# A change to a kernel

A Trainium2 kernel in raw Bass. Each change is traced through the code before it is run; then its result is given, and at the end why.

## The inputs

The reference program's inputs, by name, type and shape:

~~~text
x: float32 [8192, 64]
adj: int32 [8192, 8192]
L0_gnn_W: float32 [2, 64, 64]
L0_gnn_lin_w: float32 [2, 128, 32]
L0_gnn_lin_b: float32 [2, 32]
L0_gnn_attn: float32 [2, 32, 1]
L0_gnn_mlp_w: float32 [192, 64]
L0_gnn_mlp_b: float32 [64]
L1_gnn_weight: float32 [128, 64]
L1_gnn_bias: float32 [64]
~~~

## The kernel

This version passes the check below. Parts that the changes do not touch are left out, as marked.

~~~python
import concourse.bass as bass
from concourse import mybir
from contextlib import ExitStack
FP32 = mybir.dt.float32
BF16 = mybir.dt.bfloat16
FP16 = mybir.dt.float16
FP8 = mybir.dt.float8e4
I32 = mybir.dt.int32
U32 = mybir.dt.uint32
U8 = mybir.dt.uint8
I8 = mybir.dt.int8
ALU = mybir.AluOpType
# ... lines 13 to 15 left out
P = 128
N = 8192
C = 64
CE = C + 1
HID = 32
T = N // P
# ... lines 22 to 24 left out
CHJ = 1024
NCH = N // CHJ
QC = CHJ // 256
TC = CHJ // P
RG1 = 512
IT1 = RG1 // P
NG1 = N // RG1
RG2 = 1024
IT2 = RG2 // P
NG2 = N // RG2
CB = CHJ * RG1 // P
WC = 3 * CE
ONE = 0x38383838
FSC = 4096.0
class Chain:
    def __init__(self, eng, sem, base=0):
        self.eng, self.sem, self.base, self.k = eng, sem, base, 0
    def step(self, ins):
        self.k += 1
        ins.then_inc(self.sem, 1)
        wait_apart(self.eng, self.sem, self.base + self.k)
def wait_apart(eng, sem, value):
    eng.wait_ge(sem, value)
    eng.nop(nofuse=True)
def prime(eng, *sems, by=1):
    for sem in sems:
        eng.sem_inc(sem, by)
def wait_primed(eng, sem, value):
    wait_apart(eng, sem, value + 1)
def gnn_program(nc, x, adj, w, lin_w, lin_b, attn, mlp_w, mlp_b, w1, bias1, out):
    ctx = ExitStack()
    with ctx:
        def sb(name, shape, dt):
            return ctx.enter_context(nc.sbuf_tensor(name, shape, dt))
        def sem(name):
            return ctx.enter_context(nc.semaphore(name))
        codes_d = nc.dram_tensor("codes_d", (NG1, NCH, P, CB), U8).ap()
        h0_d = nc.dram_tensor("h0_d", (P, T * C), FP32).ap()
        xres_d = nc.dram_tensor("xres_d", (P, T * C), FP32).ap()
        urow = sb("urow", [P, N], FP32)
        wsplit = sb("wsplit", [P, T, 2 * WC], BF16)
        hw = sb("hw", [P, T, CE], FP32)
# ... lines 67 to 69 left out
        expv = sb("expv", [P, T, 2], FP32)
        meanw = sb("meanw", [P, CE], FP32)
        sm = sb("sm", [P, 8 * T], FP32)
        rsum = sb("rsum", [P, IT2, 2, CE], FP32)
        pa = sb("pa", [P, IT2, CE], FP32)
        pb = sb("pb", [P, IT2, CE], FP32)
# ... lines 76 to 91 left out
        b1b = sb("b1b", [P, C], FP32)
        region = sb("region", [P, 80 * 1024], U8)
        def at(off, n, dt):
            return region[:, off:off + n].bitcast(dt)
        KB = 1024
        bank = [ctx.enter_context(nc.psum_tensor(f"bank{i}", [P, 512], FP32)) for i in range(8)]
        ht = at(0, 32 * KB, FP32)[0:C, :]
        xr = at(32 * KB, 16 * KB, FP32).rearrange("p (t c) -> p t c", c=C)
        h0 = at(48 * KB, 16 * KB, FP32).rearrange("p (t c) -> p t c", c=C)
        tmp = at(64 * KB, 16 * KB, FP32)
# ... lines 102 to 110 left out
        def layer_norm(dve, act, name, dst):
            s_c, s_cen, s_sq, s_rv, s_sd, s_h = (sem(f"{name}_{x}") for x in
# ... lines 113 to 117 left out
            def on_vector(dve):
# ... lines 119 to 121 left out
                nc.vector.tensor_tensor(cen, xr, bc(mean), ALU.subtract).then_inc(s_cen, 1)
# ... lines 123 to 135 left out
        x_in = sem("x_loaded")
        wts = sem("weights_loaded")
        const = sem("constants_made")
        la_p, la_s, wa_p, wa_s = sem("lin_attn_product"), sem("lin_attn_copied"), sem("w_attn_product"), sem("w_attn_copied")
        lbs, h0_st, prep = sem("bias_spread"), sem("h0_stored"), sem("x_bias_chain")
        ln0_v, ln0_s, ln0_done = layer_norm(None, None, "ln0", hw[:, :, 0:C])
        NW = 16
        with nc.Block() as block:
            @block.sync
            def _(sp):
                sp.dma_start(pairs(xr), x_v).then_inc(x_in, 16)
                sp.dma_start(waug[:, 0:2, 0:C], w.rearrange("l c o -> c l o")).then_inc(wts, 16)
                sp.dma_start(waug[:, :, C + 2:], mlp_w.rearrange("(l c) o -> c l o", c=C)).then_inc(wts, 16)
                sp.dma_start(w1s[:, :], w1).then_inc(wts, 16)
                for l in range(2):
                    sp.dma_start(wt[:, l, :], w[l].rearrange("c o -> o c"), allow_slow_non_contiguous=True).then_inc(wts, 16)
                    sp.dma_start(lwt[:, l, :], lin_w[l].rearrange("c h -> h c"), allow_slow_non_contiguous=True).then_inc(wts, 16)
                sp.dma_start(att[:, :], attn.rearrange("l h o -> h (l o)"), allow_slow_non_contiguous=True).then_inc(wts, 16)
                sp.dma_start(lb[:, :], lin_b.rearrange("l h -> h l"), allow_slow_non_contiguous=True).then_inc(wts, 16)
                sp.dma_start(mlpb[:, :], mlp_b.partition_broadcast(P)).then_inc(wts, 16)
# ... lines 156 to 162 stand in the diff
                nc.gpsimd.memset(identf[:, :], 0.0).then_inc(const, 1)
                nc.gpsimd.memset(zeros[:, :], 0.0).then_inc(const, 1)
                nc.gpsimd.memset(onesf[:, :], 1.0).then_inc(const, 1)
                pool.wait_ge(const, 3)
                nc.gpsimd.affine_select(out=identf[:, :], in_=identf[:, :], compare_op=ALU.not_equal, fill=1.0,
                                        base=0, pattern=[[-1, P]], channel_multiplier=1).then_inc(const, 1)
                pool.wait_ge(const, 4)
                nc.gpsimd.tensor_copy(identb[:, :], identf[:, :]).then_inc(const, 1)
            @block.scalar
            def _(act):
# ... lines 173 to 182 stand in the diff
                nc.vector.tensor_copy(la[:, :, :], bank[0][0:C, 0:4].rearrange("p (l k) -> p l k", k=2)).then_inc(la_s, 1)
                dve.wait_ge(wa_p, 1)
                ch = Chain(dve, wa_s)
                ch.step(nc.vector.tensor_copy(waug[:, 0:2, C:C + 2], bank[1][0:C, 0:4].rearrange("p (l k) -> p l k", k=2)))
                ch.step(nc.vector.tensor_copy(cb[:, :], bank[2][:, 0:2]))
                ch.step(nc.vector.tensor_copy(wub[:, :, :], waug[:, 0:2, C + 1:C + 2].to_broadcast([C, 2, P])))
            @block.tensor
            def _(pe):
                pe.wait_ge(wts, NWT)
                for l in range(2):
                    for k in range(2):
                        last = nc.tensor.matmul(bank[0][0:C, 2 * l + k:2 * l + k + 1],
                                                lwt[:, l, C * (1 - k):C * (2 - k)], att[:, l:l + 1], start=True, stop=True)
                last.then_inc(la_p, 1)
                pe.wait_ge(la_s, 1)
                for l in range(2):
                    nc.tensor.matmul(bank[1][0:C, 2 * l:2 * l + 2], wt[:, l, :], la[:, l, :], start=True, stop=True)
                pe.wait_ge(lbs, 1)
                for l in range(2):
                    last = nc.tensor.matmul(bank[2][:, l:l + 1], lbb[:, l, :], att[:, l:l + 1], start=True, stop=True)
                last.then_inc(wa_p, 1)
        def boundary(l):
            s = lambda n: sem(f"b{l}_{n}")
            loaded, negp, expd, h_ready = s("loaded"), s("neg_part"), s("exp_done"), s("h_ready")
            vch, htp, hte = s("vchain"), s("h_transposed"), s("h_copied")
# ... lines 208 to 215 stand in the diff
            if not gat:
                ln_v, ln_s, ln_done = layer_norm(None, None, "ln1", nx[:, :, C:2 * C])
            minp = lambda k: tmp[:, (k % 2) * 512:(k % 2 + 1) * 512].rearrange("p (t c) -> p t c", c=C)
            expo = lambda k: tmp[:, 1024 + (k % 2) * 512:1024 + (k % 2 + 1) * 512].rearrange("p (t c) -> p t c", c=C)
            vmax, vmall = sm[:, 6 * T:6 * T + 1], sm[:, 6 * T + 1:6 * T + 2]
# ... lines 221 to 249 stand in the diff
                        if k >= 2:
                            pe.wait_ge(hte, k - 1)
                        if l > 0:
                            pe.wait_ge(h_ready, k // 2 + 1)
                        for i in range(4):
                            last = nc.tensor.transpose(bank[k % 2][0:C, i * P:(i + 1) * P], hw[:, 4 * k + i, 0:C], identf[:, :])
                        last.then_inc(htp, 1)
                    transposes(0)
                    for k in range(NB):
# ... lines 259 to 261 left out
                        if k >= 2:
                            pe.wait_ge(out_v2, k - 1)
# ... lines 264 to 267 left out
                        for i in range(4):
# ... lines 269 to 273 left out
                            last = nc.tensor.matmul(bank[6 + k % 2][:, i * C:(i + 1) * C], lhs, waug[:, l, C + 2:],
                                                    start=True, stop=True)
                        last.then_inc(prod, 1)
                    if gat:
                        pe.wait_ge(col, 1)
                        nc.tensor.matmul(bank[0][:, 0:CE], onesf[:, :], meanw[:, :], start=True, stop=True).then_inc(colp, 1)
                @block.scalar
                def _(act):
                    def exp_part(k):
                        if l > 0:
# ... lines 284 to 289 stand in the diff
                        if gat:
                            act.wait_ge(prod, k + 1)
                            nc.scalar.activation(urow[:, 512 * k:512 * (k + 1)], bank[2 + k % 2][:, :], ACT.Identity,
                                                 bias=cb[:, l:l + 1])
                            pw = bank[4 + k % 2][:, 0:4 * (C + 2)].rearrange("p (t c) -> p t c", c=C + 2)
                            nc.scalar.activation(hw[:, 4 * k:4 * k + 4, 0:C], pw[:, :, 0:C], ACT.Copy)
                            nc.scalar.activation(vu[:, 4 * k:4 * k + 4, :], pw[:, :, C:C + 2], ACT.Copy).then_inc(out_a, 1)
                    if gat:
                        act.wait_ge(ea, 1)
                        nc.scalar.activation(rowf[:, :, :], rowf[:, :, :], ACT.Exp)
                        nc.scalar.activation(expv[:, :, :], expv[:, :, :], ACT.Exp).then_inc(eb, 1)
# ... lines 301 to 303 left out
                def _(dve):
                    ch = Chain(dve, vch)
                    def rows_finish_a(k):
                        ts = slice(8 * k, 8 * k + 8)
# ... lines 308 to 310 left out
                        nc.vector.tensor_scalar(minp(k), hw[:, ts, 0:C], 0.0, None, ALU.min).then_inc(negp, 1)
                    def rows_finish_b(k):
                        ts = slice(8 * k, 8 * k + 8)
# ... lines 314 to 316 left out
                        nc.vector.scalar_tensor_tensor(hw[:, ts, 0:C], h0[:, ts, :], ALPHA, hw[:, ts, 0:C],
                                                       ALU.mult, ALU.add).then_inc(h_ready, 1)
# ... lines 319 to 329 left out
                    for k in range(NB):
# ... lines 331 to 337 left out
                        nc.vector.tensor_tensor(xr[:, 4 * k:4 * k + 4, :], xr[:, 4 * k:4 * k + 4, :],
                                                bank[6 + k % 2][:, 0:4 * C].rearrange("p (t c) -> p t c", c=C),
                                                ALU.add).then_inc(out_v2, 1)
                    dve.wait_ge(out_v2, NB)
                    if gat:
                        dve.wait_ge(out_a, NB)
# ... lines 344 to 346 left out
                        nc.vector.tensor_reduce(meanw[:, :], hw[:, :, :].rearrange("p t c -> p c t"), AX.X, ALU.add).then_inc(col, 1)
# ... lines 348 to 352 left out
                        ch.step(nc.vector.tensor_scalar(zt, vu[:, :, 1], cv, None, ALU.add))
                        ch.step(nc.vector.tensor_scalar(z2, zt, ALPHA, None, ALU.mult))
                        ch.step(nc.vector.tensor_tensor(mx, zt, z2, ALU.max))
                        ch.step(nc.vector.scalar_tensor_tensor(rowf[:, :, 0], zt, SHIFT, mx, ALU.subtract, ALU.subtract))
                        nc.vector.tensor_tensor(rowf[:, :, 1], z2, mx, ALU.subtract).then_inc(ea, 1)
# ... lines 358 to 364 stand in the diff
                        big = ht_all[:, 0:T * C].rearrange("p (t c) -> p t c", c=C)
                        ch.step(nc.vector.tensor_scalar(big, nx[:, :, C:2 * C], FSC, None, ALU.mult))
# ... lines 367 to 380 stand in the diff
            hwt = hw[:, bass.ds(g * nt, nt), :]
            f = rowf[:, bass.ds(g * nt, nt), :]
            a, b = pa[:, 0:nt, :], pb[:, 0:nt, :]
            ch.step(nc.gpsimd.tensor_tensor(a, rsum[:, 0:nt, 0, :], f[:, :, 0:1].to_broadcast([P, nt, CE]), ALU.mult))
            ch.step(nc.gpsimd.tensor_tensor(b, rsum[:, 0:nt, 1, :], f[:, :, 1:2].to_broadcast([P, nt, CE]), ALU.mult))
# ... lines 386 to 389 left out
            nc.gpsimd.tensor_tensor(hwt, a, b, ALU.add).then_inc(used, 1)
        def masks(dve, m8, s8, on, off, on_ready, off_ready, base):
            nc.vector.scalar_tensor_tensor(on, s8, ONE, m8, ALU.bitwise_and, ALU.bitwise_and).then_inc(on_ready, 1)
            wait_primed(dve, on_ready, base + 1)
            nc.vector.scalar_tensor_tensor(off, m8, ONE, on, ALU.bitwise_and, ALU.bitwise_xor).then_inc(off_ready, 1)
        def columns(buf, n_gh, it):
            v = buf.bitcast(FP8).rearrange("k (g q i b) -> k g q b i", g=n_gh, q=QC, b=2)
            gh, r = it // IT1, it % IT1
            q, b = r // 2, r % 2
            return [v[:, gh, t // 2, t % 2, 256 * q:256 * (q + 1)].rearrange("k (p b) -> k b p", b=2)[:, b, :]
                    for t in range(TC)]
        def first_layer():
            s = lambda n: sem(f"f_{n}")
            two = lambda n: [sem(f"f_{n}{i}") for i in range(2)]
            adj_in, coded, tp_done = two("adj_loaded"), two("coded"), two("codes_transposed")
            sgn, on_r, off_r, used = s("signs"), two("on_ready"), two("off_ready"), two("masks_used")
# ... lines 406 to 411 stand in the diff
            sbuf_ = [at(56 * KB + i * 4 * KB, 4 * KB, I8) for i in range(2)]
            onb = [at(64 * KB + i * 4 * KB, 4 * KB, U8) for i in range(2)]
            offb = [at(72 * KB + i * 4 * KB, 4 * KB, U8) for i in range(2)]
            adj_v = adj.rearrange("(g t p) j -> g p t j", t=IT1, p=P)
            H = NCH // 2
            acc = bank[0:4]
            with nc.Block() as block:
                @block.sync
                def _(sp):
                    with sp.Fori(0, NG1) as g:
                        for c in range(NCH):
                            wait_primed(sp, coded[c % 2], g * H + c // 2)
                            sp.dma_start(adjb[c % 2], adj_v[g, :, :, c * CHJ:(c + 1) * CHJ]).then_inc(adj_in[c % 2], 16)
                @block.scalar
                def _(act):
                    prime(act, *m_st, by=16)
                    with act.Fori(0, NG1) as g:
                        for c in range(NCH):
                            wait_primed(act, on_r[c % 2], g * H + c // 2)
                            sv = sbuf_[c % 2].rearrange("k (q i b) -> k q b i", q=QC, b=2)
                            for t in range(TC):
                                last = nc.scalar.activation(sv[:, t // 2, t % 2, :], urow[:, bass.ds(g * RG1, RG1)], ACT.Sign,
                                                            bias=negv[:, c * TC + t:c * TC + t + 1], scale=-1.0)
                            last.then_inc(sgn, 1)
                            for h in range(2):
                                wait_primed(act, out_of[2 * (c % 2) + h], g * H + c // 2 + 1)
                            act.dma_start(codes_d[g, c], mbuf[c % 4]).then_inc(m_st[c % 4], 16)
                    for i in range(4):
                        act.wait_ge(m_st[i], 16 * (1 + NG1 * NCH // 4))
                @block.vector
                def _(dve):
                    prime(dve, *coded, *on_r, *off_r, *out_of, acc_out)
                    def convert(g, c):
                        wait_apart(dve, adj_in[c % 2], (g * H + c // 2 + 1) * 16)
# ... lines 446 to 453 stand in the diff
                                wait_primed(dve, tp_done[c % 2], (g * H + c // 2) * 2 + h + 1)
                                nc.vector.tensor_copy(mbuf[c % 4].bitcast(U32)[:, 512 * h:512 * (h + 1)],
                                                      bank[4 + b][:, :].bitcast(U32)).then_inc(out_of[b], 1)
                            for h in range(2):
                                wait_primed(dve, out_of[2 * (c % 2) + h], g * H + c // 2 + 1)
                            wait_apart(dve, sgn, g * NCH + c + 1)
                            wait_primed(dve, used[c % 2], (g * H + c // 2) * IT1)
# ... lines 461 to 464 left out
                        wait_primed(dve, joined, g)
                        for it in range(IT1):
                            wait_primed(dve, used[1], (g * H + H - 1) * IT1 + it + 1)
                            nc.vector.tensor_reduce(rsum[:, it, :, :], acc[it][:, 0:2 * WC].rearrange(
# ... lines 469 to 480 stand in the diff
                @block.tensor
                def _(pe):
                    prime(pe, *tp_done, *used)
                    def transposes(g, c):
                        wait_primed(pe, coded[c % 2], g * H + c // 2 + 1)
                        cv = code[c % 2].bitcast(BF16).rearrange("p (t q k) -> p t q k", t=IT1, q=QC)
                        for h in range(2):
                            b = 2 * (c % 2) + h
                            wait_primed(pe, out_of[b], g * H + c // 2)
                            tp = bank[4 + b][:, :].bitcast(BF16)
                            for q in range(2):
                                for t in range(IT1):
                                    last = nc.tensor.transpose(tp[:, q * 512 + t * P:q * 512 + (t + 1) * P],
                                                               cv[:, t, 2 * h + q, :], identb[:, :])
                            last.then_inc(tp_done[c % 2], 1)
                    def group(g, last):
# ... lines 497 to 502 stand in the diff
                            for it in range(IT1):
                                if c == 0:
                                    nc.tensor.matmul(acc[it][:, 0:2 * WC], identb[:, :], zeros[:, 0:2 * WC], start=True, stop=False,
                                                     skip_group_check=True)
                                on_c, off_c = columns(onb[c % 2], 1, it), columns(offb[c % 2], 1, it)
                                for t in range(TC):
                                    nc.tensor.matmul(acc[it][:, 0:WC], on_c[t], wsplit[:, c * TC + t, 0:WC], start=False,
                                                     stop=False, skip_group_check=True)
                                    end = nc.tensor.matmul(acc[it][:, WC:2 * WC], off_c[t], wsplit[:, c * TC + t, WC:2 * WC], start=False,
                                                           stop=(c == NCH - 1 and t == TC - 1), skip_group_check=True)
                                end.then_inc(used[c % 2], 1)
                    transposes(0, 0)
                    with pe.Fori(0, NG1 - 1) as g:
                        group(g, False)
                    group(NG1 - 1, True)
        def later_layer():
            s = lambda n: sem(f"s_{n}")
# ... lines 520 to 525 stand in the diff
            H = NCH // 2
            GH = IT2 // IT1
            with nc.Block() as block:
                @block.sync
                def _(sp):
                    with sp.Fori(0, NG2) as g:
                        for c in range(NCH):
                            wait_primed(sp, off_r[c % 2], g * H + c // 2)
                            sp.dma_start(mbuf[c % 2].rearrange("p (a x) -> p a x", a=GH),
                                         codes_d[bass.ds(g * GH, GH), c].rearrange("a p x -> p a x")).then_inc(m_in[c % 2], 16)
                @block.scalar
                def _(act):
                    with act.Fori(0, NG2) as g:
                        for c in range(NCH):
                            wait_primed(act, on_r[c % 2], g * H + c // 2)
                            sv = sbuf_[c % 2].rearrange("k (a q i b) -> k q b a i", a=GH, q=QC, b=2)
                            for t in range(TC):
                                last = nc.scalar.activation(sv[:, t // 2, t % 2, :, :],
                                                            urow[:, bass.ds(g * RG2, RG2)].rearrange("p (a i) -> p a i", a=GH),
                                                            ACT.Sign, bias=negv[:, c * TC + t:c * TC + t + 1], scale=-1.0)
                            last.then_inc(sgn, 1)
# ... lines 547 to 567 stand in the diff
                        rows_join(pool, nc, g, IT2, None, joined, pch)
                @block.tensor
                def _(pe):
# ... lines 571 to 576 stand in the diff
                                    wait_primed(pe, acc_out[it], g)
                                    nc.tensor.matmul(bank[it][:, 0:2 * WC], identb[:, :], zeros[:, 0:2 * WC], start=True, stop=False,
                                                     skip_group_check=True)
                                on_c, off_c = columns(onb[c % 2], GH, it), columns(offb[c % 2], GH, it)
                                for t in range(TC):
                                    nc.tensor.matmul(bank[it][:, 0:WC], on_c[t], wsplit[:, c * TC + t, 0:WC], start=False,
                                                     stop=False, skip_group_check=True)
                                    end = nc.tensor.matmul(bank[it][:, WC:2 * WC], off_c[t], wsplit[:, c * TC + t, WC:2 * WC], start=False,
                                                           stop=(c == NCH - 1 and t == TC - 1), skip_group_check=True)
# ... lines 586 to 597 stand in the diff
                @block.sync
# ... lines 599 to 623 stand in the diff
                            nc.vector.reciprocal(nonb[:, 0:nt], av[:, :, 2 * C])
                            ch.step(nc.vector.tensor_reduce(pa[:, 0:nt, 0:C], av[:, :, 0:2 * C].rearrange(
                                "p t (j c) -> p t c j", j=2), AX.X, ALU.add))
                            nc.vector.scalar_tensor_tensor(dst, pa[:, 0:nt, 0:C], 1.0 / FSC,
# ... lines 628 to 650 stand in the diff
            NB = 16
            nt = [at(i * 2 * KB, 2 * KB, FP32) for i in range(2)]
            with nc.Block() as block:
                @block.tensor
                def _(pe):
                    def transposes(k):
                        if k >= 2:
                            pe.wait_ge(cp, k - 1)
                        for i in range(4):
                            last = nc.tensor.transpose(bank[k % 2][:, i * P:(i + 1) * P], nx[:, 4 * k + i, :], identf[:, :])
                        last.then_inc(tp, 1)
                    transposes(0)
                    for k in range(NB):
                        if k + 1 < NB:
                            transposes(k + 1)
                        pe.wait_ge(cp, k + 1)
                        if k >= 2:
                            pe.wait_ge(ad, k - 1)
                        for i in range(4):
                            last = nc.tensor.matmul(bank[2 + k % 2][:, i * C:(i + 1) * C], nt[k % 2][:, i * P:(i + 1) * P], w1s[:, :],
                                                    start=True, stop=True)
                        last.then_inc(pr, 1)
                @block.scalar
                def _(act):
                    for k in range(NB):
                        act.wait_ge(tp, k + 1)
                        if k >= 2:
                            act.wait_ge(pr, k - 1)
                        nc.scalar.activation(nt[k % 2], bank[k % 2][:, :], ACT.Copy).then_inc(cp, 1)
                @block.vector
                def _(dve):
                    for k in range(NB):
                        dve.wait_ge(pr, k + 1)
                        nc.vector.tensor_tensor(xr[:, 4 * k:4 * k + 4, :], xr[:, 4 * k:4 * k + 4, :],
                                                bank[2 + k % 2][:, 0:4 * C].rearrange("p (t c) -> p t c", c=C),
                                                ALU.add).then_inc(ad, 1)
                @block.sync
                def _(sp):
                    for k in range(4):
                        sp.wait_ge(ad, 4 * k + 4)
                        sp.dma_start(out_v[:, 8 * k:8 * k + 8, :], pairs(xr)[:, 8 * k:8 * k + 8, :]).then_inc(st, 16)
                    sp.wait_ge(st, 64)
# ... lines 693 to 716 left out
~~~

## The check

Each version is built for the chip and then run in the instruction-level simulator with its race detector on. The run must end, and the outputs must be finite and agree with the reference within bounds. A version can fail by a data race, a semaphore race, a deadlock, NaN or inf, wrong values, a read of memory that it has not written, or a refusal by the build. The simulator fills memory that was never written with NaN and refuses most reads of bytes that still belong to an earlier tile. The race detector takes semaphore waits and drains, with what follows from them, as order. Queue order serves between TensorE's matmuls and transposes, except in the row-tile case below; on another engine it does not order a compute instruction's write after an earlier compute instruction's read, whatever the distance. It also counts as data races, when nothing orders them, two engines on one PSUM bank and 32-partition quadrant, reads included; two matmuls from different row tiles of one tiling mode into one bank and quadrant; and two Pool instructions in which different Q7 cores both read or both write the same 16 partitions, the cores being counted from each operand's start partition. A wait on an engine's compute instruction covers its earlier compute instructions. Most reads of SBUF or PSUM bytes last written under another tensor's name are refused, padding included.

## Change 1, to the kernel above

~~~diff
--- before.py
+++ after.py
@@ -156,7 +156,6 @@
                 sp.dma_start(b1b[:, :], bias1.partition_broadcast(P)).then_inc(wts, 16)
                 sp.wait_ge(ln0_done, 1)
                 sp.dma_start(h0_d.rearrange("p (t c) -> p t c", c=C), hw[:, :, 0:C]).then_inc(h0_st, 16)
-                sp.wait_ge(h0_st, 16)
             NWT = 16 * 11
             @block.gpsimd
             def _(pool):
@@ -173,10 +172,10 @@
                 ln0_s(act)
             @block.vector
             def _(dve):
+                dve.wait_ge(x_in, 16)
+                ln0_v(dve)
                 dve.wait_ge(wts, NWT)
                 nc.vector.tensor_copy(lbb[:, :, :], lb[:, :].unsqueeze(2).to_broadcast([HID, 2, P])).then_inc(lbs, 1)
-                dve.wait_ge(x_in, 16)
-                ln0_v(dve)
                 dve.wait_ge(ln0_done, 1)
                 nc.vector.tensor_tensor(xr, xr, mlpb[:, :].unsqueeze(1).to_broadcast([P, T, C]), ALU.add).then_inc(prep, 1)
                 dve.wait_ge(la_p, 1)
@@ -208,8 +207,7 @@
             prod, out_a, out_v2 = s("products"), s("taken_by_scalar"), s("taken_by_vector")
             vm, vall, col, colp, mean_ok = s("v_max_part"), s("v_max"), s("col_sum"), s("col_product"), s("mean_ready")
             ea, eb = s("exp_args"), s("exps")
-            wdone, pch, stored = s("w_split"), s("pool_chain"), s("stored")
-            ones = s("ones_set")
+            stored = s("stored")
             NB = 16
             HB = 8
             gat = l < 2
@@ -221,29 +219,19 @@
             cv = sm[:, 6 * T + 2:6 * T + 3]
             rden = sm[:, 5 * T:6 * T]
             ht_all = at(0, 32 * KB, FP32)
-            def split(ch, eng, s):
-                base = s * 2 * KB
-                for k in range(8):
-                    ts = slice(8 * k, 8 * k + 8)
-                    full = tmp[:, base:base + 8 * CE].rearrange("p (t c) -> p t c", c=CE)
-                    rest = tmp[:, base + KB:base + KB + 8 * CE].rearrange("p (t c) -> p t c", c=CE)
-                    part = [wsplit[:, ts, s * WC + j * CE:s * WC + (j + 1) * CE] for j in range(3)]
-                    ch.step(eng.tensor_tensor(full, hw[:, ts, :],
-                                              expv[:, ts, s:s + 1].to_broadcast([P, 8, CE]), ALU.mult))
-                    ch.step(eng.tensor_copy(part[0], full))
-                    ch.step(eng.tensor_tensor(rest, full, part[0], ALU.subtract))
-                    ch.step(eng.tensor_copy(part[1], rest))
-                    ch.step(eng.tensor_tensor(part[2], rest, part[1], ALU.subtract))
             with nc.Block() as block:
                 @block.sync
                 def _(sp):
                     if l > 0:
+                        sp.wait_ge(h0_st, 16)
                         sp.dma_start(h0, h0_d.rearrange("p (t c) -> p t c", c=C)).then_inc(loaded, 16)
                         sp.dma_start(xr, xres_d.rearrange("p (t c) -> p t c", c=C)).then_inc(loaded, 16)
                     if gat:
-                        sp.wait_ge(out_v2, NB)
-                        sp.dma_start(xres_d.rearrange("p (t c) -> p t c", c=C), xr).then_inc(stored, 16)
-                        sp.wait_ge(stored, 16)
+                        for k in range(4):
+                            ts = slice(16 * k, 16 * k + 16)
+                            sp.wait_ge(out_v2, 4 * (k + 1))
+                            sp.dma_start(xres_d.rearrange("p (t c) -> p t c", c=C)[:, ts, :], xr[:, ts, :]).then_inc(stored, 16)
+                        sp.wait_ge(stored, 64)
                 @block.tensor
                 def _(pe):
                     def transposes(k):
@@ -284,6 +272,8 @@
                             act.wait_ge(negp, k + 1)
                             nc.scalar.activation(expo(k), minp(k), ACT.Exp).then_inc(expd, 1)
                     exp_part(0)
+                    if l == 0:
+                        act.wait_ge(h0_st, 16)
                     for k in range(NB):
                         if k % 2 == 0 and k // 2 + 1 < HB:
                             exp_part(k // 2 + 1)
@@ -358,7 +348,6 @@
                         dve.wait_ge(colp, 1)
                         ch.step(nc.vector.tensor_scalar(meanw[:, :], bank[0][:, 0:CE], 1.0 / N, None, ALU.mult))
                         dve.wait_ge(eb, 1)
-                        split(Chain(dve, wdone), nc.vector, 0)
                     else:
                         ln_v(dve)
                         dve.wait_ge(ln_done, 1)
@@ -367,14 +356,26 @@
                         ch.step(nc.vector.tensor_copy(wf16[:, :, 0:C], big))
                         ch.step(nc.vector.tensor_tensor(wf16[:, :, C:2 * C], big, wf16[:, :, 0:C], ALU.subtract))
                         ch.step(nc.vector.memset(wf16[:, :, 2 * C:2 * C + 1], 1.0))
-                        ch.step(nc.vector.tensor_tensor(xr, xr, b1b[:, :].unsqueeze(1).to_broadcast([P, T, C]), ALU.add))
                 @block.gpsimd
                 def _(pool):
                     if gat:
                         pool.wait_ge(vm, 1)
                         nc.gpsimd.partition_all_reduce(vmall, vmax, P, RMAX).then_inc(vall, 1)
-                        pool.wait_ge(eb, 1)
-                        split(Chain(pool, pch), nc.gpsimd, 1)
+        SPLIT = 5
+        def split(ch, eng, s, c, full, rest):
+            ts = slice(TC * c, TC * (c + 1))
+            part = [wsplit[:, ts, s * WC + j * CE:s * WC + (j + 1) * CE] for j in range(3)]
+            ch.step(eng.tensor_tensor(full, hw[:, ts, :], expv[:, ts, s:s + 1].to_broadcast([P, TC, CE]), ALU.mult))
+            ch.step(eng.tensor_copy(part[0], full))
+            ch.step(eng.tensor_tensor(rest, full, part[0], ALU.subtract))
+            ch.step(eng.tensor_copy(part[1], rest))
+            ch.step(eng.tensor_tensor(part[2], rest, part[1], ALU.subtract))
+        def split_on(ch, c):
+            flat = rsum[:, :, :, :].rearrange("p t s c -> p (t s c)")
+            split(ch, nc.vector, 0, c, flat[:, 0:TC * CE].rearrange("p (t c) -> p t c", c=CE),
+                  flat[:, TC * CE:2 * TC * CE].rearrange("p (t c) -> p t c", c=CE))
+        def split_off(ch, c):
+            split(ch, nc.gpsimd, 1, c, pa[:, :, :], pb[:, :, :])
         def rows_join(pool, nc, g, nt, ready, used, psem):
             STEPS = 5
             ch = Chain(pool, psem, g * STEPS)
@@ -406,6 +407,7 @@
             out_of = [s(f"copied_bank{i}") for i in range(4)]
             m_st = [s(f"codes_stored{i}") for i in range(4)]
             acc_out, joined, pch = s("sums_taken"), s("rows_joined"), s("pool_chain")
+            w_on, w_off = s("on_side_split"), s("off_side_split")
             adjb = [at(i * 16 * KB, 16 * KB, I32).rearrange("p (t j) -> p t j", t=IT1) for i in range(2)]
             code = [at(32 * KB + i * 4 * KB, 4 * KB, FP8) for i in range(2)]
             mbuf = [at(40 * KB + i * 4 * KB, 4 * KB, U8) for i in range(4)]
@@ -446,8 +448,11 @@
                         wait_primed(dve, tp_done[c % 2], (g * H + c // 2) * 2)
                         nc.vector.tensor_scalar(code[c % 2], adjb[c % 2].rearrange("p t j -> p (t j)"), 0.0, 1.5,
                                                 ALU.max, ALU.min, saturate=False).then_inc(coded[c % 2], 1)
-                    def group(g, last):
-                        for c in range(NCH):
+                    ws = Chain(dve, w_on)
+                    def group(g, first=False, last=False):
+                        for c in range(NCH):
+                            if first:
+                                split_on(ws, c)
                             wait_apart(dve, m_st[c % 4], (g * 2 + c // 4 + 1) * 16)
                             for h in range(2):
                                 b = 2 * (c % 2) + h
@@ -469,12 +474,16 @@
                                 "p (s j c) -> p s c j", s=2, j=3), AX.X, ALU.add).then_inc(acc_out, 1)
                     convert(0, 0)
                     convert(0, 1)
-                    with dve.Fori(0, NG1 - 1) as g:
-                        group(g, False)
-                    group(NG1 - 1, True)
+                    group(0, first=True)
+                    with dve.Fori(1, NG1 - 1) as g:
+                        group(g)
+                    group(NG1 - 1, last=True)
                 @block.gpsimd
                 def _(pool):
                     prime(pool, joined)
+                    ws = Chain(pool, w_off)
+                    for c in range(NCH):
+                        split_off(ws, c)
                     with pool.Fori(0, NG1) as g:
                         wait_primed(pool, acc_out, (g + 1) * IT1)
                         rows_join(pool, nc, g, IT1, acc_out, joined, pch)
@@ -497,6 +506,8 @@
                         for c in range(NCH):
                             if not (last and c + 1 >= NCH):
                                 transposes(g, c + 1)
+                            pe.wait_ge(w_on, SPLIT * (c + 1))
+                            pe.wait_ge(w_off, SPLIT * (c + 1))
                             wait_primed(pe, off_r[c % 2], g * H + c // 2 + 1)
                             if c == 0:
                                 wait_primed(pe, acc_out, g * IT1)
@@ -520,6 +531,7 @@
             two = lambda n: [sem(f"s_{n}{i}") for i in range(2)]
             m_in, on_r, off_r, used = two("codes_loaded"), two("on_ready"), two("off_ready"), two("masks_used")
             sgn, joined, pch = s("signs"), s("rows_joined"), s("pool_chain")
+            w_on, w_off = s("on_side_split"), s("off_side_split")
             acc_out = [s(f"sums_taken{i}") for i in range(IT2)]
             mbuf, sbuf_, onb, offb = ([at((8 * i + 16 * k) * KB, 8 * KB, dt) for i in range(2)]
                                       for k, dt in enumerate((U8, I8, U8, U8)))
@@ -547,21 +559,38 @@
                 @block.vector
                 def _(dve):
                     prime(dve, *on_r, *off_r, *acc_out)
-                    with dve.Fori(0, NG2) as g:
-                        for c in range(NCH):
-                            wait_apart(dve, m_in[c % 2], (g * H + c // 2 + 1) * 16)
-                            wait_apart(dve, sgn, g * NCH + c + 1)
-                            wait_primed(dve, used[c % 2], (g * H + c // 2) * IT2)
-                            masks(dve, mbuf[c % 2].bitcast(U32), sbuf_[c % 2].bitcast(U32), onb[c % 2].bitcast(U32),
-                                  offb[c % 2].bitcast(U32), on_r[c % 2], off_r[c % 2], g * H + c // 2)
+                    ws = Chain(dve, w_on)
+                    def chunk(g, c):
+                        n = g * H + c // 2
+                        wait_apart(dve, m_in[c % 2], (n + 1) * 16)
+                        wait_apart(dve, sgn, g * NCH + c + 1)
+                        wait_primed(dve, used[c % 2], n * IT2)
+                        masks(dve, mbuf[c % 2].bitcast(U32), sbuf_[c % 2].bitcast(U32), onb[c % 2].bitcast(U32),
+                              offb[c % 2].bitcast(U32), on_r[c % 2], off_r[c % 2], n)
+                    def group(g, first=False, last=False):
+                        for c in range(1, NCH):
+                            if first:
+                                split_on(ws, c)
+                            chunk(g, c)
+                        if not last:
+                            chunk(g, NCH)
                         wait_primed(dve, joined, g)
                         for it in range(IT2):
                             wait_primed(dve, used[1], (g * H + H - 1) * IT2 + it + 1)
                             nc.vector.tensor_reduce(rsum[:, it, :, :], bank[it][:, 0:2 * WC].rearrange(
                                 "p (s j c) -> p s c j", s=2, j=3), AX.X, ALU.add).then_inc(acc_out[it], 1)
+                    split_on(ws, 0)
+                    chunk(0, 0)
+                    group(0, first=True)
+                    with dve.Fori(1, NG2 - 1) as g:
+                        group(g)
+                    group(NG2 - 1, last=True)
                 @block.gpsimd
                 def _(pool):
                     prime(pool, joined)
+                    ws = Chain(pool, w_off)
+                    for c in range(NCH):
+                        split_off(ws, c)
                     with pool.Fori(0, NG2) as g:
                         for it in range(IT2):
                             wait_primed(pool, acc_out[it], g + 1)
@@ -571,6 +600,8 @@
                     prime(pe, *used)
                     with pe.Fori(0, NG2) as g:
                         for c in range(NCH):
+                            pe.wait_ge(w_on, SPLIT * (c + 1))
+                            pe.wait_ge(w_off, SPLIT * (c + 1))
                             wait_primed(pe, off_r[c % 2], g * H + c // 2 + 1)
                             for it in range(IT2):
                                 if c == 0:
@@ -586,12 +617,16 @@
                                 end.then_inc(used[c % 2], 1)
         def mean_layer():
             s = lambda n: sem(f"m_{n}")
-            two = lambda n: [sem(f"m_{n}{i}") for i in range(2)]
-            m_in, mixed, eq, used = two("codes_loaded"), two("mixed"), two("equal_one"), two("masks_used")
+            S4 = 4
+            four = lambda n: [sem(f"m_{n}{i}") for i in range(S4)]
+            m_in, mixed, eq, used = four("codes_loaded"), four("mixed"), four("equal_one"), four("masks_used")
+            biased = s("bias_added")
             taken = [s(f"sums_taken{i}") for i in range(3)]
             rd, vch = s("degree_inverted"), s("vchain")
-            mbuf, ebuf = ([at((8 * i + 16 * k) * KB, 8 * KB, U8) for i in range(2)] for k in range(2))
-            H = NCH // 2
+            spare = wsplit[:, :, :].rearrange("p t c -> p (t c)")[:, T * (2 * C + 1):].bitcast(U8)
+            mbuf = [spare[:, 8 * i * KB:8 * (i + 1) * KB] for i in range(S4)]
+            ebuf = [at(8 * i * KB, 8 * KB, U8) for i in range(S4)]
+            H = NCH // S4
             GH = IT2 // IT1
             MC = 2 * C + 1
             with nc.Block() as block:
@@ -599,25 +634,25 @@
                 def _(sp):
                     with sp.Fori(0, NG2) as g:
                         for c in range(NCH):
-                            wait_primed(sp, mixed[c % 2], g * H + c // 2)
-                            sp.dma_start(mbuf[c % 2].rearrange("p (a x) -> p a x", a=GH),
-                                         codes_d[bass.ds(g * GH, GH), c].rearrange("a p x -> p a x")).then_inc(m_in[c % 2], 16)
+                            wait_primed(sp, mixed[c % S4], g * H + c // S4)
+                            sp.dma_start(mbuf[c % S4].rearrange("p (a x) -> p a x", a=GH),
+                                         codes_d[bass.ds(g * GH, GH), c].rearrange("a p x -> p a x")).then_inc(m_in[c % S4], 16)
                 @block.vector
                 def _(dve):
                     prime(dve, *mixed, *taken)
                     with dve.Fori(0, NG2) as g:
                         for c in range(NCH):
-                            n = g * H + c // 2
-                            wait_apart(dve, m_in[c % 2], (n + 1) * 16)
-                            wait_primed(dve, used[c % 2], n * IT2)
-                            m32, e32 = mbuf[c % 2].bitcast(U32), ebuf[c % 2].bitcast(U32)
+                            n = g * H + c // S4
+                            wait_apart(dve, m_in[c % S4], (n + 1) * 16)
+                            wait_primed(dve, used[c % S4], n * IT2)
+                            m32, e32 = mbuf[c % S4].bitcast(U32), ebuf[c % S4].bitcast(U32)
                             nc.vector.scalar_tensor_tensor(e32, m32, 1, m32, ALU.logical_shift_left,
-                                                           ALU.bitwise_xor).then_inc(mixed[c % 2], 1)
-                            wait_primed(dve, mixed[c % 2], n + 1)
-                            nc.vector.tensor_scalar(e32, e32, 0x08080808, None, ALU.bitwise_and).then_inc(eq[c % 2], 1)
+                                                           ALU.bitwise_xor).then_inc(mixed[c % S4], 1)
+                            wait_primed(dve, mixed[c % S4], n + 1)
+                            nc.vector.tensor_scalar(e32, e32, 0x08080808, None, ALU.bitwise_and).then_inc(eq[c % S4], 1)
                         for k in range(3):
                             nt = min(3, IT2 - 3 * k)
-                            wait_primed(dve, used[1], (g * H + H - 1) * IT2 + 3 * k + nt)
+                            wait_primed(dve, used[S4 - 1], (g * H + H - 1) * IT2 + 3 * k + nt)
                             av = bank[k][:, 0:nt * MC].rearrange("p (t c) -> p t c", c=MC)
                             dst = nx[:, bass.ds(g * IT2 + 3 * k, nt), 0:C]
                             ch = Chain(dve, vch, g * 3 + k)
@@ -628,23 +663,26 @@
                                                            nonb[:, 0:nt].unsqueeze(2).to_broadcast([P, nt, C]),
                                                            ALU.mult, ALU.mult).then_inc(taken[k], 1)
                             wait_primed(dve, taken[k], g + 1)
+                @block.gpsimd
+                def _(pool):
+                    nc.gpsimd.tensor_tensor(xr, xr, b1b[:, :].unsqueeze(1).to_broadcast([P, T, C]), ALU.add).then_inc(biased, 1)
                 @block.tensor
                 def _(pe):
                     prime(pe, *used)
                     with pe.Fori(0, NG2) as g:
                         for c in range(NCH):
-                            wait_apart(pe, eq[c % 2], g * H + c // 2 + 1)
+                            wait_apart(pe, eq[c % S4], g * H + c // S4 + 1)
                             for it in range(IT2):
                                 k, o = it // 3, (it % 3) * MC
                                 if c == 0 and it % 3 == 0:
                                     wait_primed(pe, taken[k], g)
                                     nc.tensor.matmul(bank[k][:, 0:3 * MC], identb[:, :], zeros[:, 0:3 * MC], start=True, stop=False,
                                                      skip_group_check=True)
-                                cols = columns(ebuf[c % 2], GH, it)
+                                cols = columns(ebuf[c % S4], GH, it)
                                 for t in range(TC):
                                     end = nc.tensor.matmul(bank[k][:, o:o + MC], cols[t], wf16[:, c * TC + t, :], start=False,
                                                            stop=(c == NCH - 1 and t == TC - 1), skip_group_check=True)
-                                end.then_inc(used[c % 2], 1)
+                                end.then_inc(used[c % S4], 1)
         def finish():
             s = lambda n: sem(f"o_{n}")
             tp, cp, pr, ad, st = s("transposed"), s("copied"), s("products"), s("added"), s("stored")
~~~

### Trace

1. Hunks in order.
- Opening block, SP: the `h0_st` wait goes. DVE: `ln0_v` moves ahead of the `wts` wait.
- `boundary`: `wdone`, `pch`, `ones` and the old `split` go. SP waits `h0_st` for l>0. `xres_d` is stored in four pieces. ACT waits `h0_st` at l==0. The `xr += b1b` step goes.
- New `split_on` (scratch `rsum`) and `split_off` (scratch `pa`, `pb`), per chunk of 8 tiles.
- `first_layer`: `w_on`, `w_off`; DVE group 0 is peeled; Pool splits first; PE has two new waits.
- `later_layer`: the same, and DVE takes chunk 0 of group g+1 before the reduces of group g.
- `mean_layer`: four slots, `mbuf` in the tail of `wsplit`, `ebuf` in region 0..32 KB, bias add on Pool.

2. Opening block order. Does `ln0_v` before `wts` form a cycle? DVE needs `x_in` 16, then the ACT half of the norm. PE waits `wts`, sends `la_p`, waits `la_s`, later `lbs`. DVE now sends `lbs` after `ln0_v`, and nothing printed in the norm waits on PE. The add of `mlpb` still follows `dve.wait_ge(wts, NWT)`. The inner norm lines are left out; its printed line reads only `xr` and a mean.

3. The h0 store now outlives its block. It reads `hw[:, :, 0:C]` and writes `h0_d`. Who next writes those bytes? At l=0 ACT writes `hw[:, 4 * k:4 * k + 4, 0:C]`; in front of the loop stands `act.wait_ge(h0_st, 16)`. PE transposes of `hw` only read. The printed DVE writes of `hw` belong to l>0, and the left-out DVE lines 344-346 come after `dve.wait_ge(out_a, NB)`, which follows the ACT wait. The read of `h0_d` at l=1 follows SP's own `h0_st` wait. One DMA alone uses that semaphore, so 16 means it has fully landed.

4. `xres_d` pieces. Piece k=0 covers tiles 0..15 and waits `out_v2` 4; DVE steps 0..3 write tiles 0..15. k=3 covers tiles 48..63 and waits 16. All four pieces add 64, and the wait is for 64. At l=1 can piece 0 overwrite `xres_d` while it is still being loaded? The DVE add must have waited for `loaded` before it reads `xr`; that wait is in left-out lines, but the old adds needed it just the same. Two DMAs share `loaded`, so only a wait for 32 would cover both; it cannot be seen.

5. Scratch size. `rsum` per partition is 8*2*65 = 1040 floats; `split_on` uses 0:520 and 520:1040, an exact fit. `pa` and `pb` are [P, 8, 65], and TC = 8. The split's inputs are tensors with start partition 0; fp32 times fp32 and bf16 outputs are legal on Pool and need no PSUM.

6. Writers before the readers: `expv` comes from ACT in the boundary block, and DVE waits `eb` there. Pool no longer does; its read is in the next block. That rests on the block end as an order for all engines. `identf`, made on Pool with `const`, is read by PE transposes in `boundary` with no printed `const` wait there, so the kernel's structure already uses block ends that way.

7. First layer, chunk by chunk. DVE group 0: c=0 makes `w_on` 5, c=7 makes 40. PE waits `SPLIT * (c + 1)`: 5, 10, ..., 40. Pool makes `w_off` 5..40 without waiting on anyone. Cycle? PE at c issues `transposes(g, c+1)` before the new waits; DVE at c+1 needs `tp_done` for c+1, already issued. DVE at c splits before its masks, so `off_r` implies the split anyway. In later groups both semaphores stay at 40 and the waits fall through.

8. Does `rows_join` destroy `hw` before a split reads it? Pool waits `acc_out` (g+1)*4 beyond the priming 1, and apart from that 1 DVE increments it only in the reduces after all eight splits. Pool's own splits come earlier in its stream, each step waited. `rsum` is written by the reduces after the last chained step of `split_on`; Pool reads it only after `acc_out`. `pa` and `pb` are reused after the chain. The final split value is read by PE after 5(c+1) on both chains, while later chunks write other tiles.

9. Group ranges. `Fori(1, NG1 - 1)` gives 1..14, with 0 and 15 outside: 16 groups. Later layer: 0, 1..6, 7: 8 groups.

10. Later layer look-ahead. `chunk(g, NCH)`: g=0, c=8 gives n = 4, slot 0. It waits `m_in[0]` 80, `sgn` 9, `used[0]` 32 (primed 33). SP's DMA for (1,0) needs `off_r[0]` at 4, met after c=6. ACT for (1,0) needs `on_r[0]` 4. PE gives `used[0]` 32 after c=0,2,4,6. None needs `acc_out` of group 0. Deadlock? PE in group 1 waits `off_r[0]` 5, given, then `acc_out[it]` at g=1, given by the reduces, which wait `used[1]` 24+it+1 from c=7 of group 0. It closes. The last group runs c=1..7 and stops; its chunk 0 came from the look-ahead at g=6.

11. First-trip splits there: `split_on(ws, 0)`, `chunk(0, 0)`, then c=1..7 split each. All precede the first reduce, so the `rsum` scratch is free again by then. The on mask of slot 0 is overwritten only after `used[0]` 32.

12. Mean layer counts. H = 2, n = g*2 + c//4. Each slot is used twice per group, and `used[i]` rises by 8 per chunk. The reduce at g=0, k=0 waits `used[3]` 1*8+3 = 11: chunk 7 is slot 3's second use, tiles 0..2. k=2: nt = 2, 8+6+2 = 16. SP waits `mixed[c % 4]` at n before refilling `mbuf`, whose only reader is the first op. PE waits `eq` n+1.

13. Space. `wsplit` holds 64*390 = 24960 bf16. The tail starts at 64*129 = 8256 elements, byte 16512, divisible by 4, and leaves 33408 bytes; four slots need 32768. `wf16` is defined in left-out lines; with [64 x 129] two-byte elements packed from the start it ends exactly at 16512. The DMA view is 2 x 4096 bytes, and CB = 4096.

14. Bias on Pool. `xr` is region 32..48 KB; `ebuf` ends at 32 KB. Nobody else in the block touches `xr`. `b1b` is covered by the `wts` wait of an earlier block, and `finish` reads `xr` one block on. The add occurs once, after the boundary's adds.

15. Semaphores: roughly 26 + 21 + 22 for the layers plus about 20 per boundary and the opening ones, below the 256 on the core, of which some are reserved.

16. Weighing: no fault follows from the printed lines. The riskiest new access is the ACT write of `hw` while the h0 store may be in flight, closed by `act.wait_ge(h0_st, 16)`; next is `rsum` as scratch, closed by the chain steps before the reduces. What remains is the left-out layout of `wf16` and the `loaded` wait. The forecast is a pass.

Verdict before the run: it passes the check (chance of passing: 84 in 100).

### Result

The version passed the check.

## Why change 1 passed

A near version failed with a data race:

~~~text
RaceCondition: Single-core race (core 0)
WRITE(hw) without proper synchronization with prior op READ(hw) that updates h0_stored to 16, but this WRITE only waited on h0_stored >= 0. The prior op is SDMA packets on HWDGE queue of SP (qSPDynamicHW) engines 0,1,2,3,4,5,6,7,8,9,10,11,12,13,14,15 (#11 on engine 0).
Prior Instruction I-65 :  SP DMACopy wait:S[ln0_done]>=1 out=[dt.float32@h0_d_set:[[64, 8192], [1, 1], [1, 64]]] in=[dt.float32@hw_set:[[4160, 128], [65, 64], [1, 64]]] queue=qSPDynamicHW mode=Copy oob_is_err=True cce_op=AluOpType.bypass single_packet=False ant_dge_precooked=False  update:S[h0_stored]+=16
[cut]
~~~

From that version to this one:

~~~diff
--- before.py
+++ after.py
@@ -273,4 +273,6 @@
                             nc.scalar.activation(expo(k), minp(k), ACT.Exp).then_inc(expd, 1)
                     exp_part(0)
+                    if l == 0:
+                        act.wait_ge(h0_st, 16)
                     for k in range(NB):
                         if k % 2 == 0 and k // 2 + 1 < HB:
~~~

The opening block used to end only after SP's `sp.wait_ge(h0_st, 16)`. The change deletes that wait, so the DMA that stores `hw[:, :, 0:C]` to `h0_d` can still be reading `hw` when the l=0 boundary starts. There ACT writes the same bytes with `nc.scalar.activation(hw[:, 4 * k:4 * k + 4, 0:C], pw[:, :, 0:C], ACT.Copy)`. The new `act.wait_ge(h0_st, 16)` under `if l == 0` stands before the loop and orders every such write after the store.

The near version lacks only those two lines. Its message names the DMA's READ(hw), `update:S[h0_stored]+=16`, and a WRITE that "only waited on h0_stored >= 0". The writing instruction is cut from the message; it is likely the ACT copy, since the two added lines sit on that queue.

The Trainium skill's DMA page states that only the full 16 shows that all of a DMA's engines have finished. The failed run shows the other half: the end of a block that never waits for that count does not order a later write after a DMA on SP's HWDGE queue. SP's `sp.wait_ge(h0_st, 16)` at l>0 protects the later load of `h0_d`, not this write.

The trace in hindsight. The forecast was right. Step 3 decided it: it took the outlived read of `hw` to its next writer and closed it with the ACT wait, and step 16 ranked that access as the riskiest. The recount agrees: 1040 floats in `rsum`, chains of 5 to 40, `used[0]` 32 and `sgn` 9 for the look-ahead, `used[3]` 11 and 16, and 33408 spare bytes against 32768. Steps 2, 4 and 13 leaned on left-out lines (the norm, the wait on `loaded`, the layout of `wf16`), and step 6 on the block end as an order. The pass settles those for the checker only; no chip run is shown.

To carry over. When a completion wait at the end of a block is removed so that a store can overlap later work, find the next writer of the store's source as well as the next reader of its destination, and check that each has its own path from the full count of 16.
